# A change to a kernel

A Trainium2 kernel in raw Bass. Each change is traced through the code before it is run; then its result is given, and at the end why.

## The inputs

The reference program's inputs, by name, type and shape:

~~~text
x: float32 [1250, 768]
src: int32 [20000]
dst: int32 [20000]
L0_gnn_W1: float32 [1024, 768]
L0_gnn_att_src1: float32 [8, 128]
L0_gnn_att_dst1: float32 [8, 128]
L0_gnn_b1: float32 [1024]
L0_gnn_W2: float32 [768, 1024]
L0_gnn_att_src2: float32 [1, 768]
L0_gnn_att_dst2: float32 [1, 768]
L0_gnn_b2: float32 [768]
L0_mix_ln1_g: float32 [768]
L0_mix_ln1_b: float32 [768]
L0_mix_qkv_w: float32 [768, 2304]
L0_mix_qkv_b: float32 [2304]
L0_mix_w_orf: float32 [12, 64, 384]
L0_mix_proj_w: float32 [768, 768]
L0_mix_proj_b: float32 [768]
L0_mix_ln2_g: float32 [768]
L0_mix_ln2_b: float32 [768]
L0_mix_fc1_w: float32 [768, 3072]
L0_mix_fc1_b: float32 [3072]
L0_mix_fc2_w: float32 [3072, 768]
L0_mix_fc2_b: float32 [768]
L0_ffn_P: float32 [8, 768, 16]
L0_ffn_C: float32 [8, 64, 16]
L0_ffn_W1: float32 [8, 64, 16, 32]
L0_ffn_b1: float32 [8, 64, 32]
L0_ffn_W2: float32 [8, 64, 32, 16]
L0_ffn_b2: float32 [8, 64, 16]
L0_ffn_G1: float32 [128, 256]
L0_ffn_g1b: float32 [256]
L0_ffn_G2: float32 [256, 768]
L0_ffn_g2b: float32 [768]
L1_gnn_W1: float32 [768, 768]
L1_gnn_a_src1: float32 [8, 96]
L1_gnn_a_dst1: float32 [8, 96]
L1_gnn_b1: float32 [768]
L1_gnn_W2: float32 [768, 768]
L1_gnn_a_src2: float32 [1, 768]
L1_gnn_a_dst2: float32 [1, 768]
L1_gnn_b2: float32 [768]
L1_mix_W_qkv: float32 [768, 2304]
L1_mix_W_proj: float32 [768, 768]
L1_mix_b_proj: float32 [768]
L1_mix_gamma: float32 [768]
L1_mix_beta: float32 [768]
L1_mix_random_features: float32 [256, 64]
L1_ffn_w_in: float32 [512, 768]
L1_ffn_g_in: float32 [768]
L1_ffn_w_out: float32 [768, 256]
L1_ffn_g_out: float32 [256]
~~~

## The kernel

This version passes the check below. Parts that the changes do not touch are left out, as marked.

~~~python
from contextlib import ExitStack, contextmanager
import numpy as np
import concourse.bass as bass
from concourse import mybir
F32 = mybir.dt.float32
BF16 = mybir.dt.bfloat16
F32R = mybir.dt.float32r
F16 = mybir.dt.float16
I32 = mybir.dt.int32
I16 = mybir.dt.int16
ACT = mybir.ActivationFunctionType
ALU = mybir.AluOpType
AX = mybir.AxisListType
N = 1250
E = 20000
D = 768
NT = 10
TP = N // NT
KB = D // 128
# ... lines 20 to 26 left out
WS = 5
OX = 3
OW = 3
EB = 4
NEG = -3.0e38
ES, ER, EM, EH = 8, 16, 64, 32
# ... lines 33 to 38 left out
    def __init__(self, nc, name):
        self.nc, self.name, self.sems = nc, name, []
# ... lines 41 to 43 left out
    def sb(self, name, shape, dt=F32):
        return self.ctx.enter_context(self.nc.sbuf_tensor(f"{self.name}_{name}", shape, dt))
    def ps(self, name, shape, dt=F32):
        return self.ctx.enter_context(self.nc.psum_tensor(f"{self.name}_{name}", shape, dt))
    def sem(self, name):
        s = self.nc.alloc_semaphore(f"{self.name}_{name}")
        self.sems.append(s)
        return s
# ... lines 52 to 57 left out
    def __init__(self, eng, sem, base=0):
        self.eng, self.sem, self.base, self.n = eng, sem, base, 0
    def done(self, ins):
        self.n += 1
        return ins.then_inc(self.sem, 1)
    def wait(self):
        self.eng.wait_ge(self.sem, self.base + self.n)
# ... lines 65 to 72 left out
def kblocks(ap2d):
    return ap2d.rearrange("(kb p) n -> p kb n", p=128)
def split_tile(dve, full, parts, t, split):
    cols = slice(t * TP, (t + 1) * TP)
# ... lines 77 to 79 left out
def edge_norm_stage(nc, ident, src, dst, lower, key_off, key_val, adj_d, eps, x_d, normed_d, gain_cols, shift_cols, yT):
    with Stage(nc, "edge") as S:
# ... lines 82 to 85 left out
        ones = S.sb("ones", [TP, TP])
# ... lines 87 to 102 left out
        stats, mv = S.sb("stats", [TP, NT, 2, 6]), S.sb("mv", [TP, NT, 2])
        std, rstd = S.sb("std", [TP, 2, NT]), S.sb("rstd", [TP, 2, NT])
        var2, epst = S.sb("var2", [TP, NT]), S.sb("epst", [TP, 1])
        tps = S.ps("tps", [128, 2, 512])
        x_ld, gains_ld, eps_set = [S.sem("x_ld0"), S.sem("x_ld1")], S.sem("gains_ld"), S.sem("eps_set")
        var_ready, var2_ready, std_ready, rstd_ready = (S.sem(s) for s in ("var_ready", "var2_ready", "std_ready", "rstd_ready"))
        normed, y_ready, turned, full_ready, high_done, low_done, stored = (S.sem(s) for s in (
            "normed", "y_ready", "turned", "full_ready", "high_done", "low_done", "stored"))
        norm_chain, std2_ready = S.sem("norm_chain"), S.sem("std2_ready")
# ... lines 112 to 119 left out
        def tile_at(i, first):
            at = [FIRST + 5 * (t // 2) + 11 + 2 * (t % 2) for t in range(NT)]
            return at.index(i - first) if i - first in at else None
# ... lines 123 to 125 left out
        FIRST = 3
        END = FIRST + 33 + 11
# ... lines 128 to 355 left out
def performer_stage(nc, name, y_parts, w_d, bias_cols, vbias_d, feat_d, per_head, m, scale, eps, out_d, edges=None, scan=None):
# ... lines 357 to 384 left out
        w_ld, w_high, w_split, o_st = S.sem("w_ld"), S.sem("w_high"), S.sem("w_split"), S.sem("o_st")
# ... lines 386 to 643 left out
def proj_stage(nc, name, ident, attn_d, w_d, bias_d, xn_d, x_d, sum_d, eps, gain, shift, yT, ahead=(), more_shift_d=None):
# ... lines 645 to 651 left out
        bias = S.sb("bias", [TP, D])
# ... lines 653 to 655 left out
        mv = S.sb("mv", [TP, NT, 2])
        std = S.sb("std", [TP, NT])
        rstd = S.sb("rstd", [TP, NT])
        epst = S.sb("epst", [TP, 1])
        full = S.sb("full", [128, 2, KB, TP]) if turn else None
        tps = S.ps("tps", [128, 2, 1024])
# ... lines 662 to 664 left out
        w_ld, bias_ld = S.sem("w_ld"), S.sem("bias_ld")
        rows_ld, chain = S.sem("rows_ld"), S.sem("chain")
        turned, kept, h_done, h_read, var_ready, std_ready = (S.sem(s) for s in (
            "turned", "kept", "h_done", "h_read", "var_ready", "std_ready"))
# ... lines 669 to 806 left out
        bias = S.sb("bias", [128, ob_n])
        ps = S.ps("ps", [128, 2, 1536])
        w_ld = [S.sem("w_ld0"), S.sem("w_ld1")]
        bias_ld, w_high, w_split, done, kept = (S.sem(s) for s in ("bias_ld", "w_high", "w_split", "done", "kept"))
# ... lines 811 to 890 left out
def dense_add_stage(nc, name, ident, xT, kb_n, w_d, bias_cols, sum_d, out_d, ahead=(), more_bias_d=None):
    ob_n = KB
    AS = 3
    with Stage(nc, name) as S:
        w = S.sb("w", [128, 2, kb_n, 128])
        bias = S.sb("bias", [128, ob_n])
# ... lines 897 to 899 left out
        ps = S.ps("ps", [128, 1536])
        tps = S.ps("tps", [128, 1536])
        w_ld = [S.sem("w_ld0"), S.sem("w_ld1")]
        acc_ld, stored = ([S.sem(f"{s}{u}") for u in range(AS)] for s in ("acc_ld", "stored"))
        bias_ld, done, kept, turned, summed = (S.sem(s) for s in ("bias_ld", "done", "kept", "turned", "summed"))
        ahead_ld, biased = S.sem("ahead_ld"), S.sem("biased")
        with nc.Block() as block:
# ... lines 907 to 955 left out
            def _(act):
                act.wait_ge(biased, 1)
                for g in range(ob_n):
                    for c, (c0, cn) in enumerate(CHUNKS):
# ... lines 960 to 962 left out
                        act.activation(y[:, g % 2, c0:c0 + cn], ps[:, c0:c0 + cn], ACT.Identity,
                                       bias=bias[:, g:g + 1]).then_inc(kept, 1)
# ... lines 965 to 977 left out
def mask_stage(nc, ident, adj_d, mask_d, counts_d):
    half = NT // 2
    with Stage(nc, "mask") as S:
# ... lines 981 to 983 left out
        tps = S.ps("tps", [128, 2, 2048])
        adj_ld = [S.sem(f"adj_ld{g}") for g in range(half)]
        summed, turned, kept, stored = S.sem("summed"), S.sem("turned"), S.sem("kept"), S.sem("stored")
        counted = S.sem("counted")
        with nc.Block() as block:
# ... lines 989 to 1017 left out
            def _(dve):
# ... lines 1019 to 1022 left out
                for s in range(NT):
                    if s + 1 < NT:
                        add(s + 1)
                    dve.wait_ge(turned, s + 1)
                    dve.tensor_scalar(mask[:, :, s * TP:(s + 1) * TP],
# ... lines 1028 to 1034 stand in the diff
    hh = max(heads // 2, 1)
    with Stage(nc, name) as S:
# ... lines 1037 to 1044 stand in the diff
        rows = S.sb("rows", [heads * NT, TP])
        tps = S.ps("tps", [128, 2, 1024])
# ... lines 1047 to 1051 left out
        w_ld, att_ld, bias_ld = [S.sem(f"w_ld{u}") for u in range(WS)], S.sem("att_ld"), S.sem("bias_ld")
        w_high, w_split, x_high = S.sem("w_high"), S.sem("w_split"), S.sem("x_high")
        x_ready, exp_ready, low_ready, chain = S.sem("x_ready"), S.sem("exp_ready"), S.sem("low_ready"), S.sem("chain")
# ... lines 1055 to 1060 stand in the diff
            @block.sync
            def _(sp):
                if not plain:
                    move_rows(sp, bias[:], row_bcast(bias_d, TP), bias_ld)
                for t in range(NT):
# ... lines 1066 to 1068 left out
                    if t == 1:
                        for kb in range(kb_n):
                            if kb >= WS:
                                sp.wait_ge(w_split, kb - WS + 1)
# ... lines 1073 to 1081 stand in the diff
                sp.dma_start(rows_d[0:heads * N].rearrange("(a n) -> a n", n=TP), rows[:]).then_inc(stored, 16)
                sp.wait_ge(stored, 16)
                if ahead:
# ... lines 1085 to 1090 stand in the diff
            @block.tensor
            def _(pe):
                def turn_tile(t):
# ... lines 1094 to 1097 left out
                    if t >= 2:
                        pe.wait_ge(kept, t - 1)
# ... lines 1100 to 1105 stand in the diff
                    if t + 1 < NT:
# ... lines 1107 to 1124 left out
            def _(act):
# ... lines 1126 to 1132 left out
                def exp_low(t):
                    act.wait_ge(low_ready, t + 1)
                    act.activation(neg[:, t % 2, :], neg[:, t % 2, :], ACT.Exp).then_inc(exp_ready, 1)
                def high(t):
# ... lines 1137 to 1139 left out
                    act.copy(xT_hi[:, t % 2], turned_tile(t)).then_inc(x_high, 1)
# ... lines 1141 to 1144 left out
                for kb in range(kb_n):
                    act.wait_ge(w_ld[kb % WS], 16 * (kb // WS + 1))
# ... lines 1147 to 1159 left out
                act.copy(rows[:], tps[0:heads * NT, 0, 0:TP]).then_inc(rows_kept, 1)
            @block.vector
            def _(dve):
                steps_done = Chain(dve, chain)
                def terms(t):
# ... lines 1165 to 1170 left out
                    for r, to in enumerate((a_s, a_d)):
                        dve.tensor_reduce(to[:, :, t], prod[:, r, :].rearrange("p (h c) -> p h c", h=heads),
                                          AX.X, ALU.add).then_inc(reduced, 1)
                    dve.wait_ge(reduced, 2 * t + 2)
                def prepare(t):
# ... lines 1176 to 1181 left out
                    else:
                        dve.tensor_scalar(neg[:, t % 2, :], xt, 0.0, None, ALU.min).then_inc(low_ready, 1)
# ... lines 1184 to 1187 left out
                        steps_done.done(dve.tensor_scalar(neg[:, t % 2, :], neg[:, t % 2, :], -1.0, None, ALU.add))
                        steps_done.wait()
                        dve.tensor_tensor(xt, xt, neg[:, t % 2, :], ALU.add).then_inc(x_ready, 1)
                def low(t):
# ... lines 1192 to 1197 stand in the diff
                    prepare(1)
                low(0)
                for kb in range(kb_n):
                    dve.wait_ge(w_high, kb + 1)
                    dve.tensor_tensor(w_lo[:, kb, :], w[:, kb % WS, :], w_hi[:, kb, :].bitcast(F32),
                                      ALU.subtract).then_inc(w_split, 1)
                dve.wait_ge(att_ld, 64)
# ... lines 1205 to 1223 stand in the diff
    def __init__(self, S, mask, rows_d, heads, mx, room=None, slots=2):
        self.rows_d, self.heads, self.mx, self.slots = rows_d, heads, mx, slots
        self.mask_d = None if len(mask.shape) == 3 else mask
        if room is not None:
            self.mask, self.row, self.sums = room
        else:
            self.mask = mask if self.mask_d is None else S.sb("mask", [TP, NT, N], BF16)
            self.row = S.sb("row", [TP, slots, N])
            self.sums = S.sb("sums", [TP, 2, N], BF16)
        self.top = S.sb("top", [TP, 2, NT])
        self.mask_ld, self.row_ld = S.sem("mask_ld"), [S.sem("row_ld0"), S.sem("row_ld1")]
        self.top_done, self.scanned, self.paced = S.sem("top_done"), S.sem("scanned"), S.sem("paced")
# ... lines 1236 to 1248 left out
    def tiles(self, dve, hd, u, d0, d1):
        for d in range(d0, d1):
            dve.tensor_tensor_reduce(self.sums[:, d % 2, :], self.mask[:, d, :], self.row[:, u, :], 1.0, NEG,
                                     ALU.add, ALU.max, self.top[:, u, d:d + 1]).then_inc(self.top_done, 1)
# ... lines 1253 to 1255 left out
    def finish(self, dve, hd, u):
        dve.tensor_copy(self.mx[:, bass.ds(hd, 1), :], self.top[:, u:u + 1, :]).then_inc(self.scanned, 1)
# ... lines 1258 to 1261 left out
def gat_shift_stage(nc, name, ident, heads, a_s, a_d, mx, a_s02, shift_d, scan=None):
    with Stage(nc, name) as S:
        m = S.sb("m", [TP, heads, NT])
        shift = S.sb("shift", [TP, 2, heads, NT])
        rows = S.sb("rows", [heads * NT, 2, TP])
        tps = S.ps("tps", [128, 2, 512])
        chain, shift_ready = S.sem("chain"), S.sem("shift_ready")
        turned, kept, stored = S.sem("turned"), S.sem("kept"), S.sem("stored")
# ... lines 1270 to 1303 left out
def gat_attend_stage(nc, name, adj, heads, width, h, a_s, a_s02, shift_d, out_d, h_d=None, base_d=None, bias_d=None):
# ... lines 1305 to 1309 left out
    with Stage(nc, name) as S:
# ... lines 1311 to 1324 left out
        if heads == 1:
            base, bias = S.sb("base", [TP, 2, NT, per]), S.sb("bias", [TP, width])
# ... lines 1327 to 1476 left out
def one_head_project_stage(nc, name, ident, x_d, k, act_kind, bias_d, w_d, asrc_d, adst_d, mask_d, h_hi, h_lo, a_s08, a_s02, sh):
    kb_n = k // 128
    half = D // 2
    early = NT - 2
    with Stage(nc, name) as S:
# ... lines 1482 to 1484 left out
        neg = S.sb("neg", [TP, 2, k]) if act_kind == "elu" else None
        bias = S.sb("bias", [TP, k])
# ... lines 1487 to 1493 left out
        ones = S.sb("ones", [TP, TP])
        ends = S.sb("ends", [TP, 2])
        a_s, a_d = S.sb("a_s", [TP, NT]), S.sb("a_d", [TP, NT])
        top = S.sb("top", [TP, 2, NT])
        mx, m, low_shift = S.sb("mx", [TP, NT]), S.sb("m", [TP, NT]), S.sb("low_shift", [TP, NT])
        high_shift = S.sb("high_shift", [TP, NT])
        tps = S.ps("tps", [128, 2, 1024])
        hps = S.ps("hps", [128, 2, 1024])
        x_ld = [S.sem(f"x_ld{u}") for u in range(OX)]
        w_ld = [S.sem(f"w_ld{u}") for u in range(OW)]
        att_ld, bias_ld, mask_ld = S.sem("att_ld"), S.sem("bias_ld"), S.sem("mask_ld")
        w_high, w_split, x_high = S.sem("w_high"), S.sem("w_split"), S.sem("x_high")
        x_ready, exp_ready, low_ready, chain = S.sem("x_ready"), S.sem("exp_ready"), S.sem("low_ready"), S.sem("chain")
        turned, kept, h_done, h_high, h_read = (S.sem(s) for s in ("turned", "kept", "h_done", "h_high", "h_read"))
# ... lines 1508 to 1520 left out
        with nc.Block() as block:
# ... lines 1522 to 1627 left out
            def _(dve):
# ... lines 1629 to 1701 left out
                dve.scalar_tensor_tensor(out=low_shift[:], in0=a_d[:], scalar=0.2, in1=m[:],
                                         op0=ALU.mult, op1=ALU.subtract).then_inc(shift_ready, 1)
                dve.tensor_tensor(high_shift[:], a_d[:], m[:], ALU.subtract).then_inc(shift_ready, 1)
# ... lines 1705 to 1709 left out
def one_head_attend_stage(nc, name, ident, counts_d, h_hi, h_lo, a_s08, a_s02, sh, base_d, x, mv, eps=None, xT=None, bit=None):
    groups = [(0, 3), (3, 3), (6, 3), (9, 1)]
    units = [(g, s) for g in range(len(groups)) for s in range(NT)]
    count = len(units)
    US, PR = 4, 6 if bit is not None else 8
# ... lines 1715 to 1717 left out
    with Stage(nc, name) as S:
# ... lines 1719 to 1724 left out
        if norm:
            xn = S.sb("xn", [TP, 4, D])
            std, rstd, epst = S.sb("std", [TP, NT]), S.sb("rstd", [TP, NT]), S.sb("epst", [TP, 1])
# ... lines 1728 to 1743 stand in the diff
            "u_done", "e_done", "p_done", "hi_done", "lo_done", "p_used"))
# ... lines 1745 to 1758 stand in the diff
            return s, slice(t0 * TP, (t0 + tn) * TP), tn * TP
        def wait_used(eng, i):
            g, s = units[i]
            if s == NT - 1:
                eng.wait_ge(o_done, sum(groups[g]))
            else:
                eng.wait_ge(p_used, g * (NT - 1) + s + 1)
        with nc.Block() as block:
            @block.sync
            def _(sp):
                for s in range(NT // 2):
                    rows = slice(2 * s, 2 * s + 2)
                    move_rows(sp, counts[:, rows, :], tokens(counts_d)[:, rows, :], counts_ld[s])
                for g, (t0, tn) in enumerate(groups):
# ... lines 1773 to 1782 stand in the diff
                    t, c = q // 2, q % 2
# ... lines 1784 to 1791 left out
                for i in range(count):
# ... lines 1793 to 1807 left out
                    if s < NT - 1:
# ... lines 1809 to 1820 stand in the diff
            @block.scalar
            def _(act):
                def keep(q):
                    t, c = q // 2, q % 2
                    act.wait_ge(turned, q + 1)
                    act.copy(xT[:, c * KB // 2:(c + 1) * KB // 2, t * TP:(t + 1) * TP],
                             tps[:, q % 2, 0:KB // 2 * 128].rearrange("p (kb n) -> p kb n", kb=KB // 2)[:, :, 0:TP]).then_inc(xT_kept, 1)
                def root(g):
                    t0, tn = groups[g]
                    act.wait_ge(var_ready, t0 + tn)
                    act.activation(std[:, t0:t0 + tn], mv[:, t0:t0 + tn, 1], ACT.Sqrt, bias=epst[:, 0:1]).then_inc(std_ready, 1)
# ... lines 1832 to 1856 stand in the diff
                        act.wait_ge(u_done, i + 1)
                        act.activation(e[:, i % US, 0:wd], e[:, i % US, 0:wd], ACT.Exp, bias=a_s02[:, s:s + 1]).then_inc(e_done, 1)
                    if 0 < i <= count:
# ... lines 1860 to 1862 left out
                        if j >= PR:
                            wait_used(act, j - PR)
                        act.copy(hi[:, j % PR, 0:wd], e[:, j % US, 0:wd]).then_inc(hi_done, 1)
                    if bit is not None:
# ... lines 1867 to 1881 stand in the diff
                        keep(i - 29)
# ... lines 1883 to 1891 left out
            def _(dve):
                steps_done = Chain(dve, chain)
                def evict(g):
# ... lines 1895 to 1907 left out
                    for t in range(t0, t0 + tn):
# ... lines 1909 to 1912 left out
                        dve.bn_aggr(mv[:, t, :], stats[:, t, :, :]).then_inc(var_ready, 1)
                def normalise(g):
                    t0, tn = groups[g]
                    dve.wait_ge(std_ready, g + 1)
                    steps_done.done(dve.reciprocal(rstd[:, t0:t0 + tn], std[:, t0:t0 + tn]))
                    steps_done.wait()
                    for t in range(t0, t0 + tn):
                        if t >= 4:
                            dve.wait_ge(turned, 2 * (t - 4) + 2)
# ... lines 1922 to 1988 stand in the diff
                        if i >= US:
# ... lines 1990 to 2000 left out
                    if 0 <= i - 2 < count:
                        j = i - 2
                        s, cols, wd = span(j)
                        dve.wait_ge(hi_done, j + 1)
# ... lines 2005 to 2028 stand in the diff
                        normalise(i // NT - 2)
# ... lines 2030 to 2033 left out
def router_stage(nc, ident, xT, p_d, c_d, w1_d, b1_d, z_parts_d, w1_parts_d, b1_parts_d, w_parts_d, wT, g2_cols, g2_d):
    sm = ES * EM
    with Stage(nc, "router") as S:
# ... lines 2037 to 2042 left out
        top = S.sb("top", [TP, 2, ES, 8])
# ... lines 2044 to 2057 left out
        diff, exp_done, chosen, turned, w_kept = (S.sem(s) for s in ("diff", "exp_done", "chosen", "turned", "w_kept"))
        chain, z_split, w_split, w1_split, b1_split, stored, pchain = (S.sem(s) for s in (
            "chain", "z_split", "w_split", "w1_split", "b1_split", "stored", "pchain"))
        with nc.Block() as block:
            @block.sync
            def _(sp):
                sp.dma_start(pw[:], kblocks(p_d)).then_inc(p_ld, 16)
# ... lines 2065 to 2338 left out
    groups = [(0, 4), (4, 3), (7, 3)]
# ... lines 2340 to 2346 left out
        xn = S.sb("xn", [TP, NT, D])
        stats, mv = S.sb("stats", [TP, NT, 2, 6]), S.sb("mv", [TP, NT, 2])
        std, rstd, epst = S.sb("std", [TP, NT]), S.sb("rstd", [TP, NT]), S.sb("epst", [TP, 1])
        gps = S.ps("gps", [128, 2, 512])
        ops = S.ps("ops", [128, 2, 1024])
        tps = S.ps("tps", [128, 2, 512])
        part_ld = [S.sem(f"part_ld{g}") for g in range(len(groups))]
        w_ld, b_ld, const_set = S.sem("w_ld"), S.sem("b_ld"), S.sem("const_set")
        combined, up_done, gel_done, down_done, x_ready = (S.sem(s) for s in (
            "combined", "up_done", "gel_done", "down_done", "x_ready"))
        var_ready, std_ready, normed, turned, high_done, kept = (S.sem(s) for s in (
            "var_ready", "std_ready", "normed", "turned", "high_done", "kept"))
# ... lines 2359 to 2511 left out
def bitlinear_stage(nc, ident, x, bit, gout_d, out_d):
    H = bit.weights[1][1] * 128
    half = NT // 2
    with Stage(nc, "bit") as S:
        y = S.sb("y", [TP, NT, H])
        gout = S.sb("gout", [TP, H])
        ssq, std, rstd = S.sb("ssq", [TP, NT]), S.sb("std", [TP, NT]), S.sb("rstd", [TP, NT])
        epst, unround = S.sb("epst", [TP, 1]), S.sb("unround", [TP, 1])
        junk = S.sb("junk", [TP, 2, H])
        amax, ascale = S.sb("amax", [TP, NT]), S.sb("ascale", [TP, NT])
# ... lines 2522 to 2526 left out
        tps = S.ps("tps", [128, 2, 1024], BF16)
        ups = S.ps("ups", [128, 2, 1024])
        g_ld, const_set, chain = S.sem("g_ld"), S.sem("const_set"), S.sem("chain")
        turned, kept, up_done, sig_done, y_ready, sq_done = (S.sem(s) for s in (
            "turned", "kept", "up_done", "sig_done", "y_ready", "sq_done"))
        std_ready, v_ready, q_ready, out_ready, stored, back_ready = (S.sem(s) for s in (
            "std_ready", "v_ready", "q_ready", "out_ready", "stored", "back_ready"))
        with nc.Block() as block:
# ... lines 2535 to 2577 left out
            def _(act):
# ... lines 2579 to 2600 left out
                def rounded(h):
# ... lines 2602 to 2626 left out
            def _(dve):
# ... lines 2628 to 2672 left out
                dve.tensor_scalar(back[:, 0, :], bit.amax[:], bit.wmean[0:TP, 0:1], 1.0 / 127.0, ALU.mult, ALU.mult).then_inc(back_ready, 1)
# ... lines 2674 to 2689 left out
def gat_one_head(nc, name, ident, x_d, k, act_kind, bias_d, w_d, asrc_d, adst_d, counts_d, mask_d, base_d, x_of, mv_of,
                 eps=None, xT_of=None, bit_of=None):
    with ExitStack() as ctx:
        h_hi, h_lo = (ctx.enter_context(nc.sbuf_tensor(f"{name}_{s}", [TP, NT, D + 2], F32R)) for s in ("h_hi", "h_lo"))
        sh = ctx.enter_context(nc.sbuf_tensor(f"{name}_sh", [TP, 2, N], F32))
        a_s08, a_s02 = (ctx.enter_context(nc.sbuf_tensor(f"{name}_{s}", [TP, NT], F32)) for s in ("a_s08", "a_s02"))
        one_head_project_stage(nc, f"{name}proj", ident, x_d, k, act_kind, bias_d, w_d, asrc_d, adst_d, mask_d,
                               h_hi, h_lo, a_s08, a_s02, sh)
        x, mv = x_of(), mv_of()
        xT = xT_of() if xT_of is not None else None
        bit = bit_of() if bit_of is not None else None
# ... lines 2701 to 2703 left out
def gps_two_layers(nc, inp, out_d):
    def dram(name, shape, dt=F32):
        return nc.dram_tensor(name, shape, dt).ap()
    xn_d, attn_d, sum_d, x2_d = (dram(s, [N, D]) for s in ("xn_d", "attn_d", "sum_d", "x2_d"))
    counts_d = dram("counts_d", [N, N], I16)
    h0_d, h1_d = dram("h0_d", [N, 8 * 129]), dram("h1_d", [N, 8 * 97])
# ... lines 2710 to 2713 left out
    rows_d, shift_d = dram("rows_d", [8 * N]), dram("shift_d", [2, 8 * N])
    z_parts_d = dram("z_parts_d", [3, 128, N], BF16)
    w1_parts_d = dram("w1_parts_d", [3, 128, EM * EH], BF16)
    b1_parts_d = dram("b1_parts_d", [3, ES, EM * EH], BF16)
# ... lines 2718 to 2723 stand in the diff
        return sb(ctx, f"{name}_hi", [128, KB, N], F32R), sb(ctx, f"{name}_lo", [128, KB, N], F32R)
# ... lines 2725 to 2730 stand in the diff
            key_val = sb(ctx, "key_val", [TP, EC])
            parts = high_low(ctx, "y0")
            edge_norm_stage(nc, ident, inp["src"], inp["dst"], inp["lower"], key_off, key_val, adj_flat, 1e-5,
                            inp["x"], xn_d, inp["L0_mix_ln1_g"], inp["L0_mix_ln1_b"], parts)
# ... lines 2735 to 2740 left out
        with ExitStack() as graph:
            with ExitStack() as mlp:
# ... lines 2743 to 2749 left out
                dense_add_stage(nc, "fc2", ident, hidden, 4 * KB, inp["L0_mix_fc2_w"], inp["L0_mix_fc2_b"], sum_d, sum_d,
                                ahead=[(counts[:], tokens(counts_d))], more_bias_d=inp["L0_gnn_b2"])
            gat_shift_stage(nc, "gat00shift", ident, 8, a_s, a_d, mx, a_s02, shift_d)
            gat_attend_stage(nc, "gat00att", counts, 8, 128, None, a_s, a_s02, shift_d, g1a_d, h_d=h0_d)
        with ExitStack() as layer:
            with ExitStack() as ffn:
                with ExitStack() as ctx:
# ... lines 2757 to 2762 left out
                    router_stage(nc, ident, xT, inp["L0_ffn_P"], inp["L0_ffn_C"], inp["L0_ffn_W1"], inp["L0_ffn_b1"],
                                 z_parts_d, w1_parts_d, b1_parts_d, w_parts_d, wT, inp["L0_ffn_g2b"], g2_d)
                    expert_stage(nc, z_parts_d, w1_parts_d, b1_parts_d, w_parts_d, inp["spread"], inp["L0_ffn_W2"],
                                 inp["L0_ffn_b2"], wT, comb_d, g2_d, x1)
                parts = high_low(layer, "y1")
# ... lines 2768 to 2774 stand in the diff
            counts = sb(graph, "counts1", [TP, NT, N], I16)
            proj_stage(nc, "proj1", ident, attn_d, inp["L1_mix_W_proj"], inp["L1_mix_b_proj"], xn_d, x2_d, sum_d,
                       1e-5, inp["L1_mix_gamma"], inp["L1_mix_beta"], None, ahead=[(counts[:], tokens(counts_d))], more_shift_d=inp["L1_gnn_b2"])
            gat_shift_stage(nc, "gat10shift", ident, 8, a_s, a_d, mx, a_s02, shift_d)
            gat_attend_stage(nc, "gat10att", counts, 8, 96, None, a_s, a_s02, shift_d, g1b_d, h_d=h1_d)
        with ExitStack() as ctx:
            x3, _, bit = gat_one_head(nc, "gat11", ident, g1b_d, D, "elu", inp["L1_gnn_b1"], inp["L1_gnn_W2"],
                                      inp["L1_gnn_a_src2"], inp["L1_gnn_a_dst2"], counts_d, mask_d, sum_d,
# ... lines 2783 to 2789 stand in the diff
def layout(inputs):
# ... lines 2791 to 2830 left out
~~~

## The check

Each version is built for the chip and then run in the instruction-level simulator with its race detector on. The run must end, and the outputs must be finite and agree with the reference within bounds. A version can fail by a data race, a semaphore race, a deadlock, NaN or inf, wrong values, a read of memory that it has not written, or a refusal by the build. The simulator fills memory that was never written with NaN and refuses most reads of bytes that still belong to an earlier tile. The race detector takes semaphore waits and drains, with what follows from them, as order. Queue order serves between TensorE's matmuls and transposes, except in the row-tile case below; on another engine it does not order a compute instruction's write after an earlier compute instruction's read, whatever the distance. It also counts as data races, when nothing orders them, two engines on one PSUM bank and 32-partition quadrant, reads included; two matmuls from different row tiles of one tiling mode into one bank and quadrant; and two Pool instructions in which different Q7 cores both read or both write the same 16 partitions, the cores being counted from each operand's start partition. A wait on an engine's compute instruction covers its earlier compute instructions. Most reads of SBUF or PSUM bytes last written under another tensor's name are refused, padding included.

## Change 1, to the kernel above

~~~diff
--- before.py
+++ after.py
@@ -1028,7 +1028,7 @@
                                       tps[0:TP, s % 2, 0:NT * 128].rearrange("p (d n) -> p d n", d=NT)[:, :, 0:TP],
                                       0.0, NEG, ALU.is_equal, ALU.mult).then_inc(kept, 1)
 def gat_project_stage(nc, name, ident, x_d, k, act_kind, bias_d, w_d, heads, width, asrc_d, adst_d, h, a_s, a_d, rows_d,
-                      ahead=(), h_d=None):
+                      ahead=(), h_d=None, ternary=None):
     kb_n = k // 128
     oc = heads * width
     half = oc // 2
@@ -1037,8 +1037,9 @@
         w = S.sb("w", [128, WS, oc])
         w_hi, w_lo = S.sb("w_hi", [128, kb_n, oc], F32R), S.sb("w_lo", [128, kb_n, oc], F32R)
         x = S.sb("x", [TP, XS, k])
-        neg = S.sb("neg", [TP, 2, k])
-        bias = S.sb("bias", [TP, k])
+        if act_kind is not None:
+            neg = S.sb("neg", [TP, 2, k])
+            bias = S.sb("bias", [TP, k])
         xT_hi, xT_lo = S.sb("xT_hi", [128, 2, kb_n, TP], F32R), S.sb("xT_lo", [128, 2, kb_n, TP], F32R)
         att = S.sb("att", [TP, 2, oc])
         prod = S.sb("prod", [TP, 2, oc])
@@ -1055,6 +1056,12 @@
         turned, kept, h_done, h_kept, reduced = (S.sem(s) for s in ("turned", "kept", "h_done", "h_kept", "reduced"))
         rows_turned, rows_kept, stored, ones_set = (S.sem(s) for s in ("rows_turned", "rows_kept", "stored", "ones_set"))
         plain = act_kind is None
+        if ternary is not None:
+            tw = [S.sb(f"tw{r}", [128, kn * cols]) for r, (_, kn, cols) in enumerate(ternary.weights)]
+            tq = [S.sb(f"tq{r}", [128, kn * cols], BF16) for r, (_, kn, cols) in enumerate(ternary.weights)]
+            tabs, tscale, tones = S.sb("tabs", [128, 2]), S.sb("tscale", [128, 2]), S.sb("tones", [128, 128])
+            tw_ld, tabs_done, tq_ready, tq_st, tones_set = (S.sem(s) for s in (
+                "tw_ld", "tabs_done", "tq_ready", "tq_st", "tones_set"))
         def turned_tile(t):
             return tps[:, t % 2, 0:kb_n * 128].rearrange("p (kb n) -> p kb n", kb=kb_n)[:, :, 0:TP]
         with nc.Block() as block:
@@ -1073,9 +1080,16 @@
                             sp.dma_start(w[:, kb % WS, :], w_d[kb * 128:(kb + 1) * 128, :]).then_inc(w_ld[kb % WS], 16)
                         move_rows(sp, att[:, 0, :], row_bcast(asrc_d, TP), att_ld)
                         move_rows(sp, att[:, 1, :], row_bcast(adst_d, TP), att_ld)
+                        if ternary is not None:
+                            for r, (tw_d, kn, cols) in enumerate(ternary.weights):
+                                sp.dma_start(tw[r][:].rearrange("p (k n) -> p k n", k=kn), kblocks(tw_d)).then_inc(tw_ld, 16)
                 if h_d is not None:
                     sp.wait_ge(ones_set, 1)
                     for t in range(NT):
+                        if ternary is not None and t == 8:
+                            for r, (_, kn, cols) in enumerate(ternary.weights):
+                                sp.wait_ge(tq_ready, r + 1)
+                                sp.dma_start(ternary.rounded_d[r], tq[r][:]).then_inc(tq_st, 16)
                         sp.wait_ge(h_kept, t + 1)
                         move_rows(sp, h_d[t * TP:(t + 1) * TP, :], h[:, t].rearrange("p h w -> p (h w)"), h_st)
                 sp.wait_ge(rows_kept, 1)
@@ -1085,6 +1099,8 @@
                     sp.wait_ge(ahead_ld, 32 * len(ahead))
                 if h_d is not None:
                     sp.wait_ge(h_st, 32 * NT)
+                if ternary is not None:
+                    sp.wait_ge(tq_st, 32)
             @block.gpsimd
             def _(pool):
                 nc.gpsimd.memset(h[:, :, :, width:width + 1], 1.0).then_inc(ones_set, 1)
@@ -1100,6 +1116,11 @@
                     for kb in range(kb_n):
                         ins = pe.transpose(tps[:, t % 2, kb * 128:kb * 128 + TP], x[:, t % XS, kb * 128:(kb + 1) * 128],
                                            ident[0:TP, 0:TP])
+                    if ternary is not None and t == 6:
+                        pe.wait_ge(tones_set, 1)
+                        pe.wait_ge(tabs_done, 2)
+                        for r in range(2):
+                            ins = pe.matmul(tps[:, 0, 1022 + r:1023 + r], tones[:], tabs[:, r:r + 1], start=True, stop=True)
                     ins.then_inc(turned, 1)
                 turn_tile(0)
                 for t in range(NT):
@@ -1192,6 +1213,26 @@
                     dve.wait_ge(x_high, t + 1)
                     dve.tensor_tensor(xT_lo[:, t % 2], turned_tile(t), xT_hi[:, t % 2].bitcast(F32),
                                       ALU.subtract).then_inc(kept, 1)
+                def ternary_sums():
+                    for r in range(2):
+                        dve.wait_ge(tw_ld, 32)
+                        dve.tensor_reduce(tabs[:, r:r + 1], tw[r][:], AX.X, ALU.add, apply_absolute_value=True).then_inc(tabs_done, 1)
+                def ternary_scales():
+                    dve.wait_ge(turned, 7)
+                    for r, (_, kn, cols) in enumerate(ternary.weights):
+                        steps_done.done(dve.tensor_scalar(ternary.wmean[:, r:r + 1], tps[:, 0, 1022 + r:1023 + r],
+                                                          1.0 / (kn * 128 * cols), 1e-5, ALU.mult, ALU.max))
+                    steps_done.wait()
+                    steps_done.done(dve.reciprocal(tscale[:], ternary.wmean[:]))
+                    steps_done.wait()
+                def ternary_round(r):
+                    steps_done.done(dve.tensor_scalar(tw[r][:], tw[r][:], tscale[:, r:r + 1], ROUND, ALU.mult, ALU.add))
+                    steps_done.wait()
+                    steps_done.done(dve.tensor_scalar(tw[r][:], tw[r][:], ROUND, 1.0, ALU.subtract, ALU.min))
+                    steps_done.wait()
+                    dve.tensor_scalar(tq[r][:], tw[r][:], -1.0, None, ALU.max).then_inc(tq_ready, 1)
+                if ternary is not None:
+                    dve.memset(tones[:], 1.0).then_inc(tones_set, 1)
                 if not plain:
                     dve.wait_ge(bias_ld, 32)
                     prepare(0)
@@ -1205,19 +1246,28 @@
                 for t in range(NT):
                     if not plain and t + 2 < NT:
                         prepare(t + 2)
+                    if ternary is not None and t == 6:
+                        ternary_scales()
                     if t:
                         low(t)
                     if t >= 2:
                         terms(t - 2)
+                    if ternary is not None and t == 4:
+                        ternary_sums()
+                    if ternary is not None and t in (6, 7):
+                        ternary_round(t - 6)
                 terms(NT - 2)
                 terms(NT - 1)
 ROUND = 1.5 * 2.0 ** 23
+class Ternary:
+    def __init__(self, win_d, wout_d, rounded_d, wmean):
+        self.weights = ((win_d, KB, 2 * wout_d.shape[0]), (wout_d, wout_d.shape[0] // 128, D))
+        self.rounded_d, self.wmean = rounded_d, wmean
 class BitRows:
-    def __init__(self, sb, win_d, wout_d, gin_d):
-        self.weights = ((win_d, KB, 2 * wout_d.shape[0]), (wout_d, wout_d.shape[0] // 128, D))
+    def __init__(self, sb, ternary, gin_d):
+        self.weights, self.wmean, self.rounded_d = ternary.weights, ternary.wmean, ternary.rounded_d
         self.gin_d = gin_d
         self.quantised = [sb(f"w{k}q", [128, kb_n, cols], BF16) for k, (_, kb_n, cols) in enumerate(self.weights)]
-        self.wmean = sb("wmean", [128, 2])
         self.q = sb("q", [TP, NT, D], BF16)
         self.amax = sb("amax", [TP, NT])
 class MaxScan:
@@ -1728,16 +1778,11 @@
             tps = S.ps("tps", [128, 2, 512])
         if bit is not None:
             xn, gin = S.sb("xn", [TP, 3, D]), S.sb("gin", [TP, D])
-            w = S.sb("w", [128, KB * bit.weights[0][2]])
-            std, rstd, epst = S.sb("std", [TP, 2, NT]), S.sb("rstd", [TP, 2, NT]), S.sb("epst", [TP, 2])
-            var2, both_rstd, shift = S.sb("var2", [TP, NT]), S.sb("both_rstd", [TP, NT]), S.sb("shift", [TP, NT])
-            ascale, unround, ones = S.sb("ascale", [TP, NT]), S.sb("unround", [TP, 1]), S.sb("ones", [128, 128])
-            wabs, wscale = S.sb("wabs", [128, 2]), S.sb("wscale", [128, 2])
-            mps = S.ps("mps", [128, 2])
-            w_ld, gin_ld, wsum_done, wmean_done, w_ready = (S.sem(s) for s in (
-                "w_ld", "gin_ld", "wsum_done", "wmean_done", "w_ready"))
-            var2_ready, std2_ready, scale_ready, v_ready, q_ready = (S.sem(s) for s in (
-                "var2_ready", "std2_ready", "scale_ready", "v_ready", "q_ready"))
+            std, rstd, epst = S.sb("std", [TP, NT]), S.sb("rstd", [TP, NT]), S.sb("epst", [TP, 1])
+            shift, ascale = S.sb("shift", [TP, NT]), S.sb("ascale", [TP, NT])
+            rounding, unround = S.sb("rounding", [TP, 1]), S.sb("unround", [TP, 1])
+            w_ld, gin_ld, scale_ready, top_ready, rounded, v_ready, q_ready = (S.sem(s) for s in (
+                "w_ld", "gin_ld", "scale_ready", "top_ready", "rounded", "v_ready", "q_ready"))
         counts_ld = [S.sem(f"counts_ld{s}") for s in range(NT // 2)]
         x_ld = [S.sem(f"x_ld{g}") for g in range(len(groups))]
         u_done, e_done, p_done, hi_done, lo_done, p_used = (S.sem(s) for s in (
@@ -1745,14 +1790,14 @@
         o_done, o_read, var_ready, std_ready, chain = (S.sem(s) for s in ("o_done", "o_read", "var_ready", "std_ready", "chain"))
         normed, turned, xT_kept, eps_set = (S.sem(s) for s in ("normed", "turned", "xT_kept", "eps_set"))
         def group_at(i, first):
-            g = (i - first - NT - PR) // NT
-            return g if (i - first - NT - PR) % NT == 0 and 0 <= g < len(groups) else None
+            g = (i - first - NT - 3) // NT
+            return g if (i - first - NT - 3) % NT == 0 and 0 <= g < len(groups) else None
         def tile_at(i, first):
             for g, (t0, tn) in enumerate(groups):
-                if 0 <= i - first - (g + 1) * NT - PR < tn:
-                    return t0 + i - first - (g + 1) * NT - PR
+                if 0 <= i - first - (g + 1) * NT - 3 < tn:
+                    return t0 + i - first - (g + 1) * NT - 3
             return None
-        END = 5 * NT + PR + 11
+        END = 5 * NT + 17
         def span(i):
             g, s = units[i]
             t0, tn = groups[g]
@@ -1773,10 +1818,9 @@
                     move_rows(sp, x[:, t0:t0 + tn, :], tokens(base_d)[:, t0:t0 + tn, :], x_ld[g])
                 if bit is not None:
                     move_rows(sp, gin[:], row_bcast(bit.gin_d, TP), gin_ld)
-                    for r, (w_d, kb_n, cols) in enumerate(bit.weights):
-                        if r:
-                            sp.wait_ge(w_ready, r)
-                        sp.dma_start(w[:, 0:kb_n * cols].rearrange("p (k n) -> p k n", k=kb_n), kblocks(w_d)).then_inc(w_ld, 16)
+                    for r in range(2):
+                        sp.dma_start(bit.quantised[r].rearrange("p k n -> p (k n)"), bit.rounded_d[r]).then_inc(w_ld, 16)
+                    sp.wait_ge(w_ld, 32)
             @block.tensor
             def _(pe):
                 def turn(q):
@@ -1809,12 +1853,6 @@
                         ins.then_inc(p_used, 1)
                     if norm and i >= 2 * NT and i % NT < 6:
                         turn((i // NT - 2) * 6 + i % NT)
-                    if bit is not None and i in (8, 18):
-                        r = i // NT
-                        if r == 0:
-                            pe.wait_ge(eps_set, 4)
-                        pe.wait_ge(wsum_done, r + 1)
-                        pe.matmul(mps[:, r:r + 1], ones[:], wabs[:, r:r + 1], start=True, stop=True).then_inc(wmean_done, 1)
                 if norm:
                     for q in range(12, 2 * NT):
                         turn(q)
@@ -1832,25 +1870,26 @@
                 def bit_root(g):
                     t0, tn = groups[g]
                     act.wait_ge(var_ready, t0 + tn)
-                    act.activation(std[:, 0, t0:t0 + tn], mv[:, t0:t0 + tn, 1], ACT.Sqrt, bias=epst[:, 0:1]).then_inc(std_ready, 1)
-                def bit_root2(g):
-                    t0, tn = groups[g]
-                    act.wait_ge(var2_ready, g + 1)
-                    act.activation(std[:, 1, t0:t0 + tn], var2[:, t0:t0 + tn], ACT.Sqrt, bias=epst[:, 1:2]).then_inc(std2_ready, 1)
+                    act.activation(std[:, t0:t0 + tn], mv[:, t0:t0 + tn, 1], ACT.Sqrt, bias=epst[:, 0:1],
+                                   scale=1.0 + 1e-6).then_inc(std_ready, 1)
                 def bit_norm(t):
                     g = t // 3
                     act.wait_ge(scale_ready, g + 1)
                     if t >= 3:
                         act.wait_ge(q_ready, t - 2)
-                    act.activation(xn[:, t % 3, :], x[:, t, :], ACT.Identity, scale=both_rstd[:, t:t + 1],
+                    act.activation(xn[:, t % 3, :], x[:, t, :], ACT.Identity, scale=rstd[:, t:t + 1],
                                    bias=shift[:, t:t + 1]).then_inc(normed, 1)
                 def bit_round(t):
+                    act.wait_ge(top_ready, t // 3 + 1)
+                    act.activation(xn[:, t % 3, :], xn[:, t % 3, :], ACT.Identity, scale=ascale[:, t:t + 1],
+                                   bias=rounding[:, 0:1]).then_inc(rounded, 1)
+                def bit_integers(t):
                     act.wait_ge(v_ready, t + 1)
                     act.activation(bit.q[:, t, :], xn[:, t % 3, :], ACT.Identity, bias=unround[:, 0:1]).then_inc(q_ready, 1)
                 if norm:
                     act.wait_ge(eps_set, 1)
                 if bit is not None:
-                    act.wait_ge(eps_set, 4)
+                    act.wait_ge(eps_set, 3)
                 for i in range(END if bit is not None else count + 1):
                     if i < count:
                         s, cols, wd = span(i)
@@ -1867,15 +1906,15 @@
                         g = group_at(i, 2)
                         if g is not None:
                             bit_root(g)
-                        g = group_at(i, 4)
-                        if g is not None:
-                            bit_root2(g)
-                        t = tile_at(i, 6)
+                        t = tile_at(i, 4)
                         if t is not None:
                             bit_norm(t)
                         t = tile_at(i, 8)
                         if t is not None:
                             bit_round(t)
+                        t = tile_at(i, 10)
+                        if t is not None:
+                            bit_integers(t)
                     if norm and i in (20, 30, 40):
                         root(i // NT - 2)
                     if norm and 29 <= i < 35:
@@ -1922,67 +1961,37 @@
                         dve.wait_ge(var_ready, t + 1)
                         dve.tensor_scalar(xn[:, t % 4, :], x[:, t, :], mv[:, t, 0:1], rstd[:, t:t + 1],
                                           ALU.subtract, ALU.mult).then_inc(normed, 1)
-                def weight_sum(r):
-                    _, kb_n, cols = bit.weights[r]
-                    dve.wait_ge(w_ld, 16 * (r + 1))
-                    dve.tensor_reduce(wabs[:, r:r + 1], w[:, 0:kb_n * cols], AX.X, ALU.add, apply_absolute_value=True).then_inc(wsum_done, 1)
-                def weight_step(r, k):
-                    _, kb_n, cols = bit.weights[r]
-                    wt = w[:, 0:kb_n * cols]
-                    if k == 0:
-                        dve.wait_ge(wmean_done, r + 1)
-                        steps_done.done(dve.tensor_scalar(bit.wmean[:, r:r + 1], mps[:, r:r + 1], 1.0 / (kb_n * 128 * cols), 1e-5,
-                                                          ALU.mult, ALU.max))
-                        steps_done.wait()
-                        steps_done.done(dve.reciprocal(wscale[:, r:r + 1], bit.wmean[:, r:r + 1]))
-                        steps_done.wait()
-                        steps_done.done(dve.tensor_scalar(wt, wt, wscale[:, r:r + 1], ROUND, ALU.mult, ALU.add))
-                    elif k == 1:
-                        steps_done.wait()
-                        steps_done.done(dve.tensor_scalar(wt, wt, ROUND, 1.0, ALU.subtract, ALU.min))
-                    else:
-                        steps_done.wait()
-                        dve.tensor_scalar(bit.quantised[r].rearrange("p k n -> p (k n)"), wt, -1.0, None, ALU.max).then_inc(w_ready, 1)
-                def bit_var(g):
+                def bit_scale(g):
                     tiles = slice(groups[g][0], sum(groups[g]))
                     dve.wait_ge(std_ready, g + 1)
-                    steps_done.done(dve.reciprocal(rstd[:, 0, tiles], std[:, 0, tiles]))
-                    steps_done.wait()
-                    steps_done.done(dve.tensor_tensor(var2[:, tiles], rstd[:, 0, tiles], rstd[:, 0, tiles], ALU.mult))
-                    steps_done.wait()
-                    dve.tensor_tensor(var2[:, tiles], var2[:, tiles], mv[:, tiles, 1], ALU.mult).then_inc(var2_ready, 1)
-                def bit_scale(g):
-                    tiles = slice(groups[g][0], sum(groups[g]))
-                    dve.wait_ge(std2_ready, g + 1)
-                    steps_done.done(dve.reciprocal(rstd[:, 1, tiles], std[:, 1, tiles]))
-                    steps_done.wait()
-                    steps_done.done(dve.tensor_tensor(both_rstd[:, tiles], rstd[:, 0, tiles], rstd[:, 1, tiles], ALU.mult))
-                    steps_done.wait()
-                    dve.scalar_tensor_tensor(out=shift[:, tiles], in0=mv[:, tiles, 0], scalar=-1.0, in1=both_rstd[:, tiles],
+                    steps_done.done(dve.reciprocal(rstd[:, tiles], std[:, tiles]))
+                    steps_done.wait()
+                    dve.scalar_tensor_tensor(out=shift[:, tiles], in0=mv[:, tiles, 0], scalar=-1.0, in1=rstd[:, tiles],
                                              op0=ALU.mult, op1=ALU.mult).then_inc(scale_ready, 1)
-                def bit_rows(t):
+                def bit_largest(t):
                     v = xn[:, t % 3, :]
                     dve.wait_ge(normed, t + 1)
                     steps_done.done(dve.tensor_tensor(v, v, gin[:], ALU.mult))
                     steps_done.wait()
                     steps_done.done(dve.tensor_reduce(bit.amax[:, t:t + 1], v, AX.X, ALU.max, apply_absolute_value=True))
-                    steps_done.wait()
-                    steps_done.done(dve.tensor_scalar(bit.amax[:, t:t + 1], bit.amax[:, t:t + 1], 1e-5, None, ALU.max))
-                    steps_done.wait()
-                    steps_done.done(dve.reciprocal(ascale[:, t:t + 1], bit.amax[:, t:t + 1]))
-                    steps_done.wait()
-                    steps_done.done(dve.tensor_scalar(ascale[:, t:t + 1], ascale[:, t:t + 1], 127.0, None, ALU.mult))
-                    steps_done.wait()
-                    steps_done.done(dve.tensor_scalar(v, v, ascale[:, t:t + 1], ROUND, ALU.mult, ALU.add))
-                    steps_done.wait()
+                def bit_tops(g):
+                    tiles = slice(groups[g][0], sum(groups[g]))
+                    steps_done.wait()
+                    steps_done.done(dve.tensor_scalar(bit.amax[:, tiles], bit.amax[:, tiles], 1e-5, None, ALU.max))
+                    steps_done.wait()
+                    steps_done.done(dve.reciprocal(ascale[:, tiles], bit.amax[:, tiles]))
+                    steps_done.wait()
+                    dve.tensor_scalar(ascale[:, tiles], ascale[:, tiles], 127.0, None, ALU.mult).then_inc(top_ready, 1)
+                def bit_clip(t):
+                    v = xn[:, t % 3, :]
+                    dve.wait_ge(rounded, t + 1)
                     dve.tensor_scalar(v, v, ROUND + 127.0, ROUND - 128.0, ALU.min, ALU.max).then_inc(v_ready, 1)
                 if norm:
                     dve.memset(epst[:], eps).then_inc(eps_set, 1)
                 if bit is not None:
-                    dve.memset(epst[:, 0:1], 1e-5).then_inc(eps_set, 1)
-                    dve.memset(epst[:, 1:2], 1e-6).then_inc(eps_set, 1)
+                    dve.memset(epst[:], 1e-5 * 1e-6).then_inc(eps_set, 1)
+                    dve.memset(rounding[:], ROUND).then_inc(eps_set, 1)
                     dve.memset(unround[:], -ROUND).then_inc(eps_set, 1)
-                    dve.memset(ones[:], 1.0).then_inc(eps_set, 1)
                 for i in range(END if bit is not None else count + 2):
                     if i < count:
                         s, cols, wd = span(i)
@@ -2005,24 +2014,22 @@
                         dve.tensor_tensor(lo[:, j % PR, 0:wd], e[:, j % US, 0:wd], hi[:, j % PR, 0:wd].bitcast(F32),
                                           ALU.subtract).then_inc(lo_done, 1)
                     if bit is not None:
-                        if i in (10, 21):
-                            weight_sum(i // NT - 1)
-                        if i in (13, 14, 15, 24, 25, 26):
-                            weight_step(i // NT - 1, (i - 13) % 11)
                         g = group_at(i, 0)
                         if g is not None:
                             evict(g)
                         g = group_at(i, 3)
                         if g is not None:
-                            bit_var(g)
-                        g = group_at(i, 5)
-                        if g is not None:
                             bit_scale(g)
-                        t = tile_at(i, 7)
+                        t = tile_at(i, 5)
                         if t is not None:
                             if t == 0:
                                 dve.wait_ge(gin_ld, 32)
-                            bit_rows(t)
+                            bit_largest(t)
+                            if t + 1 == sum(groups[t // 3]):
+                                bit_tops(t // 3)
+                        t = tile_at(i, 9)
+                        if t is not None:
+                            bit_clip(t)
                     if norm and i in (18, 28, 38):
                         evict(i // NT - 1)
                     if norm and i in (22, 32):
@@ -2718,6 +2725,7 @@
     w_parts_d = dram("w_parts_d", [ES, 2 * EM, N], F16)
     comb_d = dram("comb_d", [EG, ES * ER, N])
     g2_d = dram("g2_d", [D])
+    rounded_d = [dram(f"rounded{r}_d", [128, cols], BF16) for r, cols in enumerate((KB * 512, 2 * D))]
     def sb(ctx, name, shape, dt=F32, side="left"):
         return ctx.enter_context(nc.sbuf_tensor(name, shape, dt, side=side))
     def high_low(ctx, name):
@@ -2725,6 +2733,7 @@
     with ExitStack() as top:
         ident = sb(top, "ident", [128, 128])
         a_s, a_d, a_s02, mx = (sb(top, s, [TP, 8, NT]) for s in ("a_s", "a_d", "a_s02", "mx"))
+        ternary = Ternary(inp["L1_ffn_w_in"], inp["L1_ffn_w_out"], rounded_d, sb(top, "wmean", [128, 2]))
         load_rows_stage(nc, "ident", inp["ident"], ident[:])
         with ExitStack() as ctx:
             key_off = sb(ctx, "key_off", [TP, EC], I32)
@@ -2768,7 +2777,7 @@
                 mix_stage(nc, ident, comb_d, inp["L0_ffn_G1"], inp["L0_ffn_g1b"], inp["L0_ffn_G2"], x1, 1e-5,
                           x2_d, xn_d, parts)
             gat_project_stage(nc, "gat10proj", ident, xn_d, D, None, None, inp["L1_gnn_W1"], 8, 96,
-                              inp["L1_gnn_a_src1"], inp["L1_gnn_a_dst1"], None, a_s, a_d, rows_d, h_d=h1_d)
+                              inp["L1_gnn_a_src1"], inp["L1_gnn_a_dst1"], None, a_s, a_d, rows_d, h_d=h1_d, ternary=ternary)
             performer_stage(nc, "perf1", parts, inp["L1_mix_W_qkv"], None, None, inp["L1_mix_random_features"], False, 256,
                             1.0, 1e-6, attn_d, scan=(mask_d, rows_d, 8, mx))
         with ExitStack() as graph:
@@ -2783,7 +2792,7 @@
                                       lambda: sb(ctx, "x3", [TP, NT, D], side="right"),
                                       lambda: sb(ctx, "mv3", [TP, NT, 2], side="right"),
                                       bit_of=lambda: BitRows(lambda s, shape, dt=F32: sb(ctx, f"bitrows_{s}", shape, dt, side="right"),
-                                                             inp["L1_ffn_w_in"], inp["L1_ffn_w_out"], inp["L1_ffn_g_in"]))
+                                                             ternary, inp["L1_ffn_g_in"]))
             bitlinear_stage(nc, ident, x3, bit, inp["L1_ffn_g_out"], out_d)
 def columns(a):
     return a.reshape(-1, 128).T
~~~

### Trace

1. The hunks in order.
   - `gat_project_stage` gains `ternary`. `neg` and `bias` are allocated only when `act_kind` is set.
   - New tensors: `tw0/1`, `tq0/1`, `tabs`, `tscale`, `tones`. New semaphores: `tw_ld`, `tabs_done`, `tq_ready`, `tq_st`, `tones_set`.
   - sync: loads `tw[r]`, stores `tq[r]` to `rounded_d[r]` before tile 8's store, and waits `tq_st` 32.
   - tensor: at `turn_tile(6)`, two one-column matmuls into `tps[:, 0, 1022:1024]`.
   - vector: memset of `tones`, `ternary_sums` at t=4, `ternary_scales` at t=6 before `low(6)`, `ternary_round` at t=6 and 7.
   - `Ternary` is new, and `BitRows` takes its weights and `wmean`.
   - `one_head_attend_stage`: the weight path is removed, one square root replaces two, and rows are split into largest, tops, round, clip and integers. `PR` becomes 3 in the schedule and `END` is 67.
   - Top level: `rounded_d`, `ternary` and the call's argument.

2. Shapes. `rounded_d` has KB*512 = 3072 and 2*768 = 1536 columns, which fits `w_out` with 256 rows: weights (6, 512) and (2, 768). So `tw` takes 12288 + 6144 bytes and `tq` 6144 + 3072, 27648 in all; `tones` adds 512. `neg` and `bias` give back 6144 + 3072 = 9216. Does it fit beside `y1`'s 60000 bytes? Visible items: `w` 15360, `w_hi/w_lo` 36864, `xT_hi/xT_lo` 12000, `att` and `prod` 12288, `h` about 31040 if it is 4-byte. With the additions and about 2300 bytes of top tensors and `rows`, this reaches roughly 198000 before `x`, at 3072 per slot. `XS` and some tensors are left out, so the total against 208 KiB cannot be formed; three or four slots fit. This stays a moderate uncertainty.

3. Is the plain path left without a tensor? `gat10proj` passes `act_kind` None. `bias_ld`'s move is under `not plain`, as are `prepare` calls, and `exp_low` only touches `neg` for elu. Names inside uncalled functions do no harm.

4. Loads and sums. `tw` loads are issued inside `t == 1`, after the weights. The wait there, `w_split` at kb=5, needs 1, which the vector queue gives after `low(0)`. `dve.wait_ge(tw_ld, 32)` takes both loads in full. `tabs[:, r:r + 1]` is fully written and `tabs_done` reaches 2.

5. Could `turn_tile(6)` deadlock? It runs in tensor iteration 5 and waits `kept` >= 5, `tones_set` 1 and `tabs_done` 2. The vector queue reaches the sums at t=4 after `low(4)` and `terms(2)`, which need turn 4 and tile 2's product. Those precede tensor iteration 5. No cycle.

6. Matmul placement. `tps` is [128, 2, 1024] fp32, so slot 0 holds two banks: columns 0–511 and 512–1023. Column 1022 starts at byte 4088, in the second bank. The transposes of tile 6 fill up to 5*128 + 125 = 765, so kb=4 and kb=5 (columns 512–636 and 640–764) are in that same second bank. Per the Trainium skill's PSUM page, `start` clears the bank's bits and not its data; nothing accumulates here, so transposed values survive. The signal `ins.then_inc(turned, 1)` now sits on the last matmul and makes `turned` 7 cover transposes and sums.

7. Who reads that bank next? The vector queue at t=6 runs `ternary_scales()` first: `dve.wait_ge(turned, 7)` followed by `tensor_scalar(ternary.wmean..., tps[:, 0, 1022 + r:1023 + r], ...)`, all 128 partitions. The scalar queue runs `high(6)`: `act.copy(xT_hi[:, t % 2], turned_tile(t))`, with t=6 reading slot 0 columns through 764, all 128 partitions. Is one ordered before the other?

8. Vector side. The wait that puts the vector engine behind `high(t)` is `dve.wait_ge(x_high, t + 1)` inside `low(t)`. At t=6 the latest one met is in `low(5)`, value 6, covering `high(5)`. `low(6)`'s wait for 7 comes after `ternary_scales`. The wait on `turned` 7 comes from the tensor queue, and the turn it marks was itself gated by `kept` 5 and `tabs_done` 2, neither of which implies `high(6)`.

9. Scalar side. The waits of `high` are in lines left out. Could one put `high(6)` after the scales? The read ends in `chain` increments; the next other vector increment is `kept` 7 in `low(6)`, which itself waits for `x_high` 7, so waiting on it would be a deadlock. The new semaphore `tq_ready` also comes only after `low(6)` and is waited on by sync alone. The two reads are therefore unordered: scalar and vector engines, same second bank of slot 0, same quadrants. The Trainium skill's PSUM page says a collision is by bank and quadrant, reads against reads included, whatever the columns.

10. Rest of the ternary path. Every in-place step on `tw[r]` is separated by `steps_done.wait()`. `tscale` is waited for before use. sync waits `tq_ready` r+1 before each store, and `tq_st` 32 closes both before the attend stage reads DRAM.

11. Attend stage. `quantised` is loaded and `w_ld` 32 waited. For group 0: evict i=13, root 15, scale 16, norm 17–19, largest 18–20 with tops at 20, round 21–23, clip 22–24, integers 23–25. `bit_norm(3)` at 27 needs `q_ready` 1, from 23. The final tile 9 has its integers at i = 10 + 43 = 53+10−10, corrected: first=10 plus 40 plus 3 gives 53, under 67. `eps_set` has three memsets and a wait for 3.

12. Arithmetic: sqrt(var*(1+1e-6) + 1e-11) equals sqrt(var+1e-5) times sqrt(var/(var+1e-5) + 1e-6). `tops` begins with a wait that covers all three `amax` columns. Values hold.

13. Weighing. The attend rewrite and the DRAM hand-over close. The space total has a hidden term and could be met earlier, at the build, but the visible figures leave room. The fault present on every schedule is step 9's: the vector read of columns 1022–1023 beside the scalar read of `turned_tile(6)` in one bank with no wait between. The forecast is a data race by PSUM bank conflict.

Verdict before the run: it fails with a data race (chance of passing: 6 in 100).

### Result

The version failed with a data race.

~~~text
PsumBankConflict: PSUM bank conflict (core 0): DVE READ(gat10proj_tps) and the earlier Activation READ(gat10proj_tps) both use PSUM bank 1, partitions 0-31, and nothing orders them: the earlier instruction is Activation instruction #1431 and engine DVE is only synchronized with Activation instructions through #1428.
Prior Instruction I-14452 : ACT TensorCopy wait:S[gat10proj_h_done]>=5 out=[dt.float32r@gat10proj_xT_hi_set:[[1500, 128], [1, 750]]] in=[dt.float32@gat10proj_tps_set:[[2048, 128], [128, 6], [1, 125]]]  update:S[gat10proj_x_high]++1
Current Instruction I-14540 : DVE TensorScalarPtr wait:S[gat10proj_turned]>=7 out=[dt.float32@wmean_set:[[2, 128], [1, 1]]] in=[dt.float32@gat10proj_tps_set+1022:[[2048, 128], [1, 1]], 0.0000025431315104166665, 0.00001] op0=AluOpType.mult reverse0=False op1=AluOpType.max reverse1=False apply_transpose=False is_tensor_scalar_addr=False is_scalar_tensor_tensor=False is_tensor_tensor_scan=False negate_second_output=False  update:S[gat10proj_chain]++1
~~~

## Trying a fix

Step 9 found this fault. The message's earlier read is `high(6)`'s copy out of `gat10proj_tps`, bank 1, ACT #1431; DVE, reading column 1022, is ordered only through #1428. A repair has to put `ternary_scales` behind `x_high` 7, yet before `low(6)` releases slot 0 through `kept`.

~~~diff
--- before.py
+++ after.py
@@ -1220,4 +1220,5 @@
                 def ternary_scales():
                     dve.wait_ge(turned, 7)
+                    dve.wait_ge(x_high, 7)
                     for r, (_, kn, cols) in enumerate(ternary.weights):
                         steps_done.done(dve.tensor_scalar(ternary.wmean[:, r:r + 1], tps[:, 0, 1022 + r:1023 + r],
~~~

The copy of `high(6)` raises `x_high` to 7, so both one-column reads follow it. `low(6)` makes the same wait immediately afterwards, so no new cycle arises. The scales still precede `kept` 7, which tensor awaits before tile 8 overwrites slot 0. The build has already placed the tensors. The remaining risk is a fault in the rewritten attend stage, which this stop may have hidden; its printed schedule and waits appear to close. Chance of passing: 88 in 100.

The patched version passed the check.

The run confirms that one wait for `x_high` 7 orders the two reads and that no second fault showed under the check; the patched version was not run on a chip. The patch cures the fault: the scales now follow the copy. The try's "has to" was too strict, since the order may also run the other way: a new semaphore raised after the scales and awaited by scalar before `high(6)` would order the two reads as well. That variant was not run, and whether it stays free of a cycle rests on left-out scalar and `terms` lines. The wait for `turned` 7 kept beside it is redundant if `high(6)` itself waits for `turned` 7, which its left-out lines would have to show.

## Why change 1 failed

Two engines on one PSUM bank and quadrant need an order, reads included, whatever the columns: the check and the Trainium skill's PSUM page both say so. Before the change the printed vector read of the slot stood in `low(t)`, behind its own `x_high` wait. A chip can be harmed: that page measured read-with-read collisions as error 1004 with wrong data. Whether these two short accesses overlap in time is not measured.

The trace in hindsight. The forecast was right, by the real cause. Steps 7 and 8 decided it.

Step 12 says that tops covers "all three `amax` columns"; the last group, (9, 1), has one.

Step 9 rested on left-out lines of `high`, and its claim that `chain` "did not advance before this change" was wrong: `terms`, part of which is left out, advances it for every tile, in the plain path too. The message confirms its conclusion. Step 3's remark on `exp_low` and step 2's total without `XS` also rested on unseen lines.

The failing run already settled the space doubt of step 2, since the version was built. The pass of the patched version settles the deadlock question of step 5 for the check.

To carry over. When a small result is parked in spare columns of a PSUM bank that another engine also accesses, check by bank and quadrant that the two engines' accesses are ordered, in one direction or the other. A producer's semaphore that releases both readers does not order them against each other.
